# Gated RWKV time mixing followed by a top-8 mixture-of-experts feed-forward layer

A Trainium2 kernel in raw Bass, and a series of changes to it. Each change is traced through the code, then its result is given.

The first four sequences pass through normalisation, the decayed scans and routing in the `wide` buffers, seven of which lie in the late halves of `w_hi` and `w_lo`; the other twelve pass singly through the `one` buffers, mostly while experts are computed. The expert work is 16 steps of 6 units, each unit taking 128 of the 3072 expert rows over 512 tokens, with weights and activations split into high and low F16 parts. Tensor issues `gate_up` two units ahead of `down`, Scalar applies Silu and rounds the high parts, Vector multiplies, and Pool forms the low parts. `ps_acc` collects one group of four sequences, and `evacuate` adds it into `xT`, which SP stores. Counting semaphores order all of it; `Chain.link` also orders dependent Vector instructions against each other.

## The inputs

The reference program's inputs, by name, type and shape:

~~~text
x: float32 [16, 128, 256]
ctx_2048: float32 [16, 128, 256]
g_xattn: float32 [1]
g_ffn: float32 [1]
L0_xattn_time_decay: float32 [256]
L0_xattn_time_first: float32 [256]
L0_ffn_gate_weight: float32 [32, 256]
L0_ffn_gate_up_proj: float32 [32, 192, 256]
L0_ffn_down_proj: float32 [32, 256, 96]
L0_ffn_layer_alpha: float32 []
~~~

## The kernel

This version passes the check below.

~~~python
from contextlib import ExitStack
import concourse.bass as bass
from concourse import mybir
F32 = mybir.dt.float32
F16 = mybir.dt.float16
BF16 = mybir.dt.bfloat16
ALU = mybir.AluOpType
ACT = mybir.ActivationFunctionType
AX = mybir.AxisListType.X
P = 128
B, T, C = 16, 128, 256
KH = C // P
NTOK = B * T
BG = 4
GTOK = BG * T
NG = B // BG
NE, TOPK, INTER = 32, 8, 96
TAU = 0.05
NJ = NE * INTER // P
WT_COLS = 2 * KH * P + C
UPS = 6
SPG = NJ // UPS
NSTEP = NG * SPG
EPS = 1e-5
NEG = -1e38
WSCALE = 64.0
XSCALE = 256.0
GU_UNSCALE = 1.0 / (WSCALE * XSCALE)
CREDIT = 3
HEAD_LINKS, TAIL_LINKS = 14, 27
class Chain:
    def __init__(self, eng, sem, base):
        self.eng, self.sem, self.base, self.n = eng, sem, base, 0
    def link(self, ins):
        self.n += 1
        ins.then_inc(self.sem, 1)
        self.eng.wait_ge(self.sem, self.base + self.n)
def rwkv_moe_kernel(nc, x, xt, ctx, params, gate_wt, weights, out):
    with ExitStack() as st:
        def sb(name, shape, dt):
            return st.enter_context(nc.sbuf_tensor(name, shape, dt))
        def sem(name):
            return st.enter_context(nc.semaphore(name))
        w_hi = sb("w_hi", [P, NJ * WT_COLS], F16)
        w_lo = sb("w_lo", [P, NJ * WT_COLS], F16)
        w_stage = sb("w_stage", [P, 3, WT_COLS], F32)
        x_nat = sb("x_nat", [P, B, C], F32)
        xT = sb("xT", [P, KH, NTOK], F32)
        ctxT = sb("ctxT", [P, KH, NTOK], F32)
        xn_hi = sb("xn_hi", [P, KH, NTOK], F16)
        xn_lo = sb("xn_lo", [P, KH, NTOK], F16)
        combT = sb("combT", [3 * NE, NTOK], BF16)
        expert_of = sb("expert_of", [3 * NE, NE, INTER], BF16)
        hidden = sb("hidden", [P, 3, GTOK], F32)
        h_hi = sb("h_hi", [P, 3, GTOK], F16)
        h_lo = sb("h_lo", [P, 3, GTOK], F16)
        par = sb("par", [P, 8], F32)
        gate_w = sb("gate_w", [P, KH, NE], F32)
        ident = sb("ident", [P, P], F32)
        ident16 = sb("ident16", [P, P], BF16)
        zeros16 = sb("zeros16", [P, P], F16)
        ones32 = sb("ones32", [P, NE], F32)
        decay = sb("decay", [P, KH], F32)
        tg = sb("tg", [P, 4], F32)
        halfpow = sb("halfpow", [P, BG], F32)
        class Work:
            pass
        def make_work(nb, take, tag):
            w = Work()
            w.nb, w.S = nb, KH * nb
            S = w.S
            w.k = take([P, S, T + 1])
            w.pp = take([P, S, T + 1])
            w.dec = take([P, S, T + 1])
            w.kv = take([P, S, T + 1])
            w.aa = take([P, S, T + 1])
            w.bb = take([P, S, T + 1])
            w.e12 = take([P, 2 * S, T])
            w.e34 = sb(f"e34{tag}", [P, 2 * S, T + 1], F32)[:]
            w.t2 = sb(f"t2{tag}", [P, S, T], F32)[:]
            w.xn = x_nat[:, 0:BG, :] if nb == BG else sb(f"xn{tag}", [P, 1, C], F32)[:]
            w.x2 = None if nb == BG else sb(f"x2{tag}", [P, S, T], F32)[:]
            w.xf = w.e12 if nb == BG else sb(f"xf{tag}", [P, S, T], F32)[:]
            for name, cols in (("st", 6), ("mv", 2), ("ve", 1), ("rs", 1), ("nt", 1), ("st2", 6), ("mv2", 2),
                               ("ve2", 1), ("rs2", 1), ("nt2", 1), ("lg", NE), ("v8", 8), ("nmx", 1), ("E", NE), ("e8", 8),
                               ("left", NE), ("s8", 1), ("r8", 1), ("vn", NE), ("act", NE), ("mem", NE),
                               ("any", 1), ("tgt", 1), ("eq", NE), ("cs", NE), ("wg", NE), ("ws", 1), ("rw", 1),
                               ("c", NE), ("res", NE)):
                setattr_(w, name, sb(name + tag, [P, nb, cols], F32)[:])
            w.c3 = sb(f"c3{tag}", [P, nb, 3, NE], BF16)[:]
            return w
        def setattr_(w, name, value):
            w.__dict__[name] = value
        late = {0: [w_hi, NJ // 2 * WT_COLS], 1: [w_lo, NJ // 2 * WT_COLS]}
        def take_late(shape):
            n = shape[1] * shape[2]
            for key in (0, 1):
                buf, at = late[key]
                if at + 2 * n <= NJ * WT_COLS:
                    late[key][1] = at + 2 * n
                    return buf[:, at:at + 2 * n].bitcast(F32).rearrange("p (s t) -> p s t", s=shape[1])
            raise ValueError("the startup's buffers don't fit")
        counter = [0]
        def take_own(shape):
            counter[0] += 1
            return sb(f"work{counter[0]}", shape, F32)[:]
        wide = make_work(BG, take_late, "_w")
        one = make_work(1, take_own, "_1")
        ps_gu = st.enter_context(nc.psum_tensor("ps_gu", [P, 2, 2, GTOK], F32))
        ps_acc = st.enter_context(nc.psum_tensor("ps_acc", [P, KH, GTOK], F32))
        ps_cb = st.enter_context(nc.psum_tensor("ps_cb", [P, GTOK], F32))
        ps_misc = st.enter_context(nc.psum_tensor("ps_misc", [P, GTOK], F32))
        gu_flat = ps_gu[:].rearrange("p a b n -> p (a b n)")
        wide.ps_kT = gu_flat[:, 0:KH * GTOK].rearrange("p (s t) -> p s t", t=T)
        wide.ps_nat = gu_flat[:, KH * GTOK:2 * KH * GTOK].rearrange("p (b c) -> p b c", c=C)
        wide.ps_xnT = wide.ps_kT
        wide.ps_lg = ps_cb[:, 0:BG * NE].rearrange("p (b e) -> p b e", e=NE)
        wide.ps_cT = ps_misc[:].bitcast(BF16)[0:3 * NE, 0:BG * T].rearrange("p (b t) -> p b t", t=T)
        one.ps_kT = ps_misc[:, C:2 * C].rearrange("p (s t) -> p s t", t=T)
        one.ps_nat = ps_misc[:, 0:C].rearrange("p (b c) -> p b c", c=C)
        one.ps_xnT = ps_misc[:, 0:C].rearrange("p (s t) -> p s t", t=T)
        one.ps_lg = ps_misc[:, 0:NE].rearrange("p (b e) -> p b e", e=NE)
        one.ps_cT = ps_misc[:].bitcast(BF16)[0:3 * NE, 0:T].rearrange("p (b t) -> p b t", t=T)
        x0_loaded = sem("x0_loaded")
        xrest_loaded = sem("xrest_loaded")
        w_loaded = [sem(f"w_loaded{i}") for i in range(3)]
        passed = sem("passed")
        consts_ready = sem("consts_ready")
        pool_step = sem("pool_step")
        pads_ready = sem("pads_ready")
        decay_exp = sem("decay_exp")
        wh_ready = sem("wh_ready")
        ws_ready = sem("ws_ready")
        w_ready = sem("w_ready")
        head_step = sem("head_step")
        var1_ready, rs1_ready, xn1_ready = sem("var1_ready"), sem("rs1_ready"), sem("xn1_ready")
        kT_ready, k_ready = sem("kT_ready"), sem("k_ready")
        d34_ready, d12_ready, e34_ready, e12_ready = (sem(n) for n in ("d34_ready", "d12_ready", "e34_ready", "e12_ready"))
        kv_ready, t2_ready, x2_ready = sem("kv_ready"), sem("t2_ready"), sem("x2_ready")
        x2_stored = sem("x2_stored")
        tail_step = sem("tail_step")
        nat_ready, var2_ready, rs2_ready, xn2_ready = (sem(n) for n in ("nat_ready", "var2_ready", "rs2_ready", "xn2_ready"))
        xnT_ready, xf_ready, xh_ready, xl_ready = (sem(n) for n in ("xnT_ready", "xf_ready", "xh_ready", "xl_ready"))
        lg_ready, nmx_ready, exp_ready, c3_ready = (sem(n) for n in ("lg_ready", "nmx_ready", "exp_ready", "c3_ready"))
        lg_taken = sem("lg_taken")
        cT_ready, comb_ready = sem("cT_ready"), sem("comb_ready")
        gu_done = sem("gu_done")
        cb_done = sem("cb_done")
        silu_ready = sem("silu_ready")
        prod_ready = sem("prod_ready")
        h_ready = sem("h_ready")
        hh_ready = sem("hh_ready")
        hl_ready = sem("hl_ready")
        down_done = sem("down_done")
        evac_ready = sem("evac_ready")
        out_done = sem("out_done")
        block = st.enter_context(nc.Block())
        def lone_wait(eng):
            eng.sem_inc(passed, 1)
        @block.sync
        def _(sp):
            for j in range(NJ):
                if j >= 3:
                    sp.wait_ge(w_ready, j - 2)
                sp.dma_start(w_stage[:, j % 3, :], weights[j]).then_inc(w_loaded[j % 3], 16)
                if j == 2:
                    for g in range(1, NG):
                        sp.dma_start(x_nat[:, BG * g:BG * g + BG, :],
                                     x[BG * g:BG * g + BG].rearrange("b t c -> t b c")).then_inc(xrest_loaded, 16)
                        sp.dma_start(xT[:, :, bass.ts(g, GTOK)], xt[g]).then_inc(xrest_loaded, 16)
                        sp.dma_start(ctxT[:, :, bass.ts(g, GTOK)], ctx[g]).then_inc(xrest_loaded, 16)
            for g in range(NG):
                sp.wait_ge(evac_ready, g + 1)
                sp.dma_start(out[g], xT[:, :, bass.ts(g, GTOK)]).then_inc(out_done, 16)
            sp.wait_ge(out_done, 16 * NG)
        def weight_high(act, j, slot, arrivals):
            act.wait_ge(w_loaded[slot], 16 * arrivals)
            nc.scalar.activation(w_hi[:, bass.ds(j * WT_COLS, WT_COLS)], w_stage[:, slot, :], ACT.Copy,
                                 scale=WSCALE).then_inc(wh_ready, 1)
        def head_act_k(act, w, ci):
            act.wait_ge(kT_ready, ci + 1)
            act.wait_ge(d34_ready, ci)
            nc.scalar.copy(w.k[:, :, 1:], w.ps_kT).then_inc(k_ready, 1)
        def head_act_exp(act, w, ci):
            act.wait_ge(d34_ready, ci + 1)
            nc.scalar.activation(w.e34[:, :, 1:], w.e34[:, :, 1:], ACT.Exp).then_inc(e34_ready, 1)
            act.wait_ge(d12_ready, ci + 1)
            nc.scalar.activation(w.e12, w.e12, ACT.Exp).then_inc(e12_ready, 1)
        def tail_act_x(act, w, b, ci):
            act.wait_ge(xnT_ready, ci + 1)
            act.wait_ge(xl_ready, ci)
            nc.scalar.activation(w.xf[:, 0:w.S, :], w.ps_xnT, ACT.Copy, scale=XSCALE).then_inc(xf_ready, 1)
            act.wait_ge(xf_ready, ci + 1)
            for kh in range(KH):
                last = nc.scalar.copy(xn_hi[:, kh, bass.ds(b * T, w.nb * T)],
                                      w.xf[:, kh * w.nb:(kh + 1) * w.nb, :].rearrange("p s t -> p (s t)"))
            last.then_inc(xh_ready, 1)
        def tail_act_exp(act, w, ci):
            act.wait_ge(nmx_ready, ci + 1)
            for i in range(w.nb):
                last = nc.scalar.activation(w.E[:, i, :], w.lg[:, i, :], ACT.Exp, bias=w.nmx[:, i, :])
            last.then_inc(exp_ready, 1)
        def tail_act_comb(act, w, b, ci):
            act.wait_ge(cT_ready, ci + 1)
            nc.scalar.copy(combT[:, bass.ds(b * T, w.nb * T)], w.ps_cT.rearrange("p b t -> p (b t)")).then_inc(comb_ready, 1)
        def unit_act_silu(act, n, s):
            act.wait_ge(gu_done, n + 1)
            act.wait_ge(hl_ready, n - 2 + CREDIT)
            nc.scalar.activation(hidden[:, s % 3, :], ps_gu[:, s % 2, 0, :], ACT.Silu,
                                 scale=GU_UNSCALE).then_inc(silu_ready, 1)
        def unit_act_high(act, n, s):
            act.wait_ge(h_ready, n + 1 + CREDIT)
            act.wait_ge(down_done, n - 2 + CREDIT)
            nc.scalar.copy(h_hi[:, s % 3, :], hidden[:, s % 3, :]).then_inc(hh_ready, 1)
        @block.scalar
        def _(act):
            act.dma_start(par[:], params).then_inc(x0_loaded, 16)
            act.dma_start(x_nat[:, 0:BG, :], x[0:BG].rearrange("b t c -> t b c")).then_inc(x0_loaded, 16)
            act.dma_start(xT[:, :, 0:GTOK], xt[0]).then_inc(x0_loaded, 16)
            act.dma_start(ctxT[:, :, 0:GTOK], ctx[0]).then_inc(x0_loaded, 16)
            act.dma_start(gate_w[:], gate_wt).then_inc(x0_loaded, 16)
            act.wait_ge(x0_loaded, 5 * 16)
            nc.scalar.activation(decay[:], par[:, 0:2], ACT.Exp)
            nc.scalar.activation(tg[:, 0:2], par[:, 4:6], ACT.Tanh).then_inc(decay_exp, 1)
            for j in range(3):
                weight_high(act, j, j % 3, j // 3 + 1)
            head_act_k(act, wide, 0)
            head_act_exp(act, wide, 0)
            for j in range(3, UPS):
                weight_high(act, j, j % 3, j // 3 + 1)
            tail_act_x(act, wide, 0, 0)
            tail_act_exp(act, wide, 0)
            tail_act_comb(act, wide, 0, 0)
            head_act_k(act, one, 1)
            head_act_exp(act, one, 1)
            def step(t, prep, tail, head):
                b = t + BG
                ci = t + 1
                for s in range(UPS):
                    n = UPS * t + s
                    unit_act_silu(act, n, s)
                    if prep:
                        weight_high(act, (t + 1) * UPS + s, s % 3, (t + 1) * 2 + s // 3 + 1)
                    unit_act_high(act, n, s)
                    if tail and s == 1:
                        tail_act_x(act, one, b, ci)
                    if tail and s == 2:
                        tail_act_exp(act, one, ci)
                    if head and s == 3:
                        head_act_k(act, one, ci + 1)
                    if head and s == 4:
                        head_act_exp(act, one, ci + 1)
                    if tail and s == 3:
                        tail_act_comb(act, one, b, ci)
            with act.Fori(0, SPG - 1) as t:
                step(t, True, True, True)
            with act.Fori(SPG - 1, NSTEP - SPG - 1) as t:
                step(t, False, True, True)
            step(NSTEP - SPG - 1, False, True, False)
            with act.Fori(NSTEP - SPG, NSTEP) as t:
                step(t, False, False, False)
        def weight_low(pool, j, slot, arrivals):
            pool.wait_ge(w_loaded[slot], 16 * arrivals)
            pool.wait_ge(wh_ready, j + 1)
            lone_wait(pool)
            nc.gpsimd.tensor_scalar(w_stage[:, slot, :], w_stage[:, slot, :], WSCALE, None, ALU.mult).then_inc(ws_ready, 1)
            pool.wait_ge(ws_ready, j + 1)
            lone_wait(pool)
            col = bass.ds(j * WT_COLS, WT_COLS)
            nc.gpsimd.tensor_tensor(w_lo[:, col], w_stage[:, slot, :], w_hi[:, col], ALU.subtract).then_inc(w_ready, 1)
        def rsqrt_pool(pool, ve, rs, ready, done, ci):
            pool.wait_ge(ready, ci + 1)
            nc.gpsimd.tensor_tensor(rs, ve, halfpow[:, 0:ve.shape[1]].unsqueeze(2), ALU.pow).then_inc(done, 1)
        def head_pool_v(pool, w, b, ci):
            S = w.S
            v = ctxT[:, :, bass.ds(b * T, w.nb * T)]
            pool.wait_ge(e34_ready, ci + 1)
            lone_wait(pool)
            for kh in range(KH):
                vk = v[:, kh, :].rearrange("p (s t) -> p s t", t=T)
                seg = slice(kh * w.nb, (kh + 1) * w.nb)
                last = nc.gpsimd.tensor_tensor(w.kv[:, seg, 1:], w.e34[:, S + seg.start:S + seg.stop, 1:], vk, ALU.mult)
            last.then_inc(kv_ready, 1)
            pool.wait_ge(e12_ready, ci + 1)
            lone_wait(pool)
            for kh in range(KH):
                vk = v[:, kh, :].rearrange("p (s t) -> p s t", t=T)
                seg = slice(kh * w.nb, (kh + 1) * w.nb)
                last = nc.gpsimd.tensor_tensor(w.t2[:, seg, :], w.e12[:, S + seg.start:S + seg.stop, :], vk, ALU.mult)
            last.then_inc(t2_ready, 1)
        def head_pool_store(pool, w, b, ci):
            pool.wait_ge(x2_ready, ci + 1)
            lone_wait(pool)
            nc.gpsimd.tensor_copy(xT[:, :, bass.ds(b * T, T)], w.x2).then_inc(x2_stored, 1)
        def tail_pool_x(pool, w, b, ci):
            pool.wait_ge(xh_ready, ci + 1)
            lone_wait(pool)
            for kh in range(KH):
                col = bass.ds(b * T, w.nb * T)
                last = nc.gpsimd.tensor_tensor(xn_lo[:, kh, col],
                                               w.xf[:, kh * w.nb:(kh + 1) * w.nb, :].rearrange("p s t -> p (s t)"),
                                               xn_hi[:, kh, col], ALU.subtract)
            last.then_inc(xl_ready, 1)
        def unit_pool_low(pool, n, s):
            pool.wait_ge(hh_ready, n + 1)
            nc.gpsimd.tensor_tensor(h_lo[:, s % 3, :], hidden[:, s % 3, :], h_hi[:, s % 3, :],
                                    ALU.subtract).then_inc(hl_ready, 1)
        @block.gpsimd
        def _(pool):
            pool.sem_inc(hl_ready, CREDIT)
            nc.gpsimd.memset(halfpow[:], -0.5)
            nc.gpsimd.memset(ident[:], 0.0)
            nc.gpsimd.memset(ident16[:], 0.0)
            nc.gpsimd.memset(zeros16[:], 0.0)
            nc.gpsimd.memset(ones32[:], 1.0)
            nc.gpsimd.memset(expert_of[:], 0.0).then_inc(pool_step, 1)
            pool.wait_ge(pool_step, 1)
            for m in (ident, ident16):
                last = nc.gpsimd.affine_select(out=m[:], in_=m[:], compare_op=ALU.not_equal, fill=1.0, base=0,
                                               pattern=[[-1, P]], channel_multiplier=1)
            last.then_inc(consts_ready, 1)
            for part in range(3):
                nc.gpsimd.affine_select(out=expert_of[:], in_=expert_of[:], compare_op=ALU.not_equal,
                                        fill=GU_UNSCALE, base=-part * NE, pattern=[[-1, NE], [0, INTER]],
                                        channel_multiplier=1).then_inc(pool_step, 1)
                pool.wait_ge(pool_step, part + 2)
            pool.sem_inc(consts_ready, 1)
            rsqrt_pool(pool, wide.ve, wide.rs, var1_ready, rs1_ready, 0)
            for j in range(3):
                weight_low(pool, j, j % 3, j // 3 + 1)
            head_pool_v(pool, wide, 0, 0)
            rsqrt_pool(pool, wide.ve2, wide.rs2, var2_ready, rs2_ready, 0)
            for j in range(3, UPS):
                weight_low(pool, j, j % 3, j // 3 + 1)
            tail_pool_x(pool, wide, 0, 0)
            rsqrt_pool(pool, one.ve, one.rs, var1_ready, rs1_ready, 1)
            head_pool_v(pool, one, BG, 1)
            def step(t, prep, tail, head):
                b = t + BG
                ci = t + 1
                for s in range(UPS):
                    n = UPS * t + s
                    unit_pool_low(pool, n, s)
                    if prep:
                        weight_low(pool, (t + 1) * UPS + s, s % 3, (t + 1) * 2 + s // 3 + 1)
                    if tail and s == 0:
                        head_pool_store(pool, one, b, ci)
                        rsqrt_pool(pool, one.ve2, one.rs2, var2_ready, rs2_ready, ci)
                    if tail and s == 1:
                        tail_pool_x(pool, one, b, ci)
                    if head and s == 1:
                        rsqrt_pool(pool, one.ve, one.rs, var1_ready, rs1_ready, ci + 1)
                    if head and s == 4:
                        head_pool_v(pool, one, b + 1, ci + 1)
            with pool.Fori(0, SPG - 1) as t:
                step(t, True, True, True)
            with pool.Fori(SPG - 1, NSTEP - SPG - 1) as t:
                step(t, False, True, True)
            step(NSTEP - SPG - 1, False, True, False)
            with pool.Fori(NSTEP - SPG, NSTEP) as t:
                step(t, False, False, False)
        def stats(ch, src, w, st_, mv, ve, ready):
            for i in range(w.nb):
                last = nc.vector.bn_stats(st_[:, i, :], src(i))
            ch.link(last)
            lone_wait(ch.eng)
            for i in range(w.nb):
                last = nc.vector.bn_aggr(mv[:, i, :], st_[:, i, :])
            ch.link(last)
            nc.vector.tensor_scalar(ve, mv[:, :, 1:2], EPS, None, ALU.add).then_inc(ready, 1)
        def normalise(dve, ch, src, dst, w, mv, ve, rs, nt, pooled, ci, done):
            dve.wait_ge(pooled, ci + 1)
            ch.link(nc.vector.tensor_tensor(nt, ve, rs, ALU.mult))
            ch.link(nc.vector.tensor_tensor(nt, nt, rs, ALU.mult))
            ch.link(nc.vector.tensor_scalar(nt, nt, -0.5, 1.5, ALU.mult, ALU.add))
            ch.link(nc.vector.tensor_tensor(rs, nt, rs, ALU.mult))
            for i in range(w.nb):
                last = nc.vector.tensor_scalar(dst(i), src(i), mv[:, i, 0:1], rs[:, i, :], ALU.subtract, ALU.mult)
            last.then_inc(done, 1)
        def head_chain(dve, ci):
            return Chain(dve, head_step, HEAD_LINKS * ci)
        def tail_chain(dve, ci):
            return Chain(dve, tail_step, TAIL_LINKS * ci)
        def head_dve_stats(dve, ch, w, b, ci):
            stats(ch, lambda i: x_nat[:, b + i, :] if isinstance(b, int) else x_nat[:, bass.ds(b, 1), :].rearrange("p a c -> p (a c)"),
                  w, w.st, w.mv, w.ve, var1_ready)
        def head_dve_norm(dve, ch, w, b, ci):
            dve.wait_ge(kT_ready, ci)
            normalise(dve, ch, lambda i: x_nat[:, b + i, :] if isinstance(b, int) else x_nat[:, bass.ds(b, 1), :].rearrange("p a c -> p (a c)"),
                      lambda i: w.xn[:, i, :], w, w.mv, w.ve, w.rs, w.nt, rs1_ready, ci, xn1_ready)
        def head_dve_max(dve, ch, w, ci):
            S, nb = w.S, w.nb
            dve.wait_ge(k_ready, ci + 1)
            ch.link(nc.vector.tensor_tensor_scan(w.pp.rearrange("p s t -> p (s t)"), w.dec.rearrange("p s t -> p (s t)"),
                                                 w.k.rearrange("p s t -> p (s t)"), NEG, ALU.add, ALU.max))
            key, before, after = w.k[:, :, 1:], w.pp[:, :, 0:T], w.pp[:, :, 1:]
            dve.wait_ge(e12_ready, ci)
            for kh in range(KH):
                seg = slice(kh * nb, (kh + 1) * nb)
                nc.vector.scalar_tensor_tensor(w.e34[:, seg, 1:], before[:, seg, :], decay[:, kh:kh + 1],
                                               after[:, seg, :], ALU.add, ALU.subtract)
            nc.vector.tensor_tensor(w.e34[:, S:, 1:], key, after, ALU.subtract).then_inc(d34_ready, 1)
            for kh in range(KH):
                seg = slice(kh * nb, (kh + 1) * nb)
                last = nc.vector.scalar_tensor_tensor(w.e12[:, S + seg.start:S + seg.stop, :], key[:, seg, :],
                                                      par[:, 2 + kh:3 + kh], before[:, seg, :], ALU.add, ALU.subtract)
            ch.link(last)
            ch.link(nc.vector.tensor_scalar(w.e12[:, 0:S, :], w.e12[:, S:, :], -1.0, 0.0, ALU.mult, ALU.min))
            nc.vector.tensor_scalar(w.e12[:, S:, :], w.e12[:, S:, :], 0.0, None, ALU.min).then_inc(d12_ready, 1)
        def head_dve_scan(dve, ch, w, ci):
            flat = lambda a: a.rearrange("p s t -> p (s t)")
            dve.wait_ge(e34_ready, ci + 1)
            nc.vector.tensor_tensor_scan(flat(w.bb), flat(w.e34[:, 0:w.S, :]), flat(w.e34[:, w.S:, :]), 0.0,
                                         ALU.mult, ALU.add)
            dve.wait_ge(kv_ready, ci + 1)
            ch.link(nc.vector.tensor_tensor_scan(flat(w.aa), flat(w.e34[:, 0:w.S, :]), flat(w.kv), 0.0,
                                                 ALU.mult, ALU.add))
        def head_dve_out(dve, ch, w, b, ci):
            dve.wait_ge(e12_ready, ci + 1)
            S = w.S
            e1, e2 = w.e12[:, 0:S, :], w.e12[:, S:, :]
            den, num = w.bb[:, :, 0:T], w.aa[:, :, 0:T]
            nc.vector.tensor_tensor(den, den, e1, ALU.mult)
            ch.link(nc.vector.tensor_tensor(num, num, e1, ALU.mult))
            nc.vector.tensor_tensor(den, den, e2, ALU.add)
            dve.wait_ge(t2_ready, ci + 1)
            ch.link(nc.vector.tensor_tensor(num, num, w.t2, ALU.add))
            ch.link(nc.vector.reciprocal(den, den))
            ch.link(nc.vector.tensor_tensor(num, num, den, ALU.mult))
            if w.x2 is not None:
                dve.wait_ge(nat_ready, ci)
                dve.wait_ge(x2_stored, ci - 1)
            for kh in range(KH):
                v = xT[:, kh, bass.ds(b * T, w.nb * T)].rearrange("p (s t) -> p s t", t=T)
                dst = v if w.x2 is None else w.x2[:, kh * w.nb:(kh + 1) * w.nb, :]
                last = nc.vector.scalar_tensor_tensor(dst, num[:, kh * w.nb:(kh + 1) * w.nb, :], tg[:, 0:1], v,
                                                      ALU.mult, ALU.add)
            last.then_inc(x2_ready, 1)
            assert ch.n <= HEAD_LINKS, ch.n
            if ch.n < HEAD_LINKS:
                dve.sem_inc(head_step, HEAD_LINKS - ch.n)
        def tail_dve_stats(dve, ch, w, ci):
            dve.wait_ge(nat_ready, ci + 1)
            stats(ch, lambda i: w.ps_nat[:, i, :], w, w.st2, w.mv2, w.ve2, var2_ready)
        def tail_dve_norm(dve, ch, w, ci):
            dve.wait_ge(xnT_ready, ci)
            dst = (lambda i: w.t2.rearrange("p s t -> p (s t)")[:, i * C:(i + 1) * C])
            normalise(dve, ch, lambda i: w.ps_nat[:, i, :], dst, w, w.mv2, w.ve2, w.rs2, w.nt2, rs2_ready, ci, xn2_ready)
        def tail_dve_logits(dve, ch, w, ci):
            dve.wait_ge(lg_ready, ci + 1)
            nc.vector.tensor_scalar(w.lg, w.ps_lg, 1.0 / XSCALE, None, ALU.mult).then_inc(lg_taken, 1)
            dve.wait_ge(lg_taken, ci + 1)
            lone_wait(dve)
            for i in range(w.nb):
                last = nc.vector.max(w.v8[:, i, :], w.lg[:, i, :])
            ch.link(last)
            nc.vector.tensor_scalar(w.nmx, w.v8[:, :, 0:1], -1.0, None, ALU.mult).then_inc(nmx_ready, 1)
        def tail_dve_route(dve, ch, w, ci):
            nbs = range(w.nb)
            dve.wait_ge(exp_ready, ci + 1)
            lone_wait(dve)
            for i in nbs:
                last = nc.vector.max(w.e8[:, i, :], w.E[:, i, :])
            ch.link(last)
            lone_wait(dve)
            for i in nbs:
                last = nc.vector.match_replace(w.left[:, i, :], w.e8[:, i, :], w.E[:, i, :], -1.0)
            nc.vector.reduce_sum(w.s8, w.e8, AX)
            ch.link(nc.vector.tensor_scalar(w.tgt, w.e8[:, :, 0:1], tg[:, 2:3], None, ALU.mult))
            nc.vector.tensor_scalar(w.mem, w.left, 0.0, None, ALU.is_lt)
            ch.link(nc.vector.scalar_tensor_tensor(w.tgt, w.e8[:, :, 7:8], tg[:, 3:4], w.tgt, ALU.mult, ALU.add))
            ch.link(nc.vector.reciprocal(w.r8, w.s8))
            for i in nbs:
                last = nc.vector.tensor_scalar(w.vn[:, i, :], w.E[:, i, :], w.r8[:, i, :], None, ALU.mult)
            ch.link(last)
            ch.link(nc.vector.tensor_scalar(w.act, w.vn, par[:, 6:7], TAU, ALU.mult, ALU.is_ge))
            nc.vector.tensor_tensor(w.act, w.act, w.mem, ALU.mult)
            for i in nbs:
                last = nc.vector.scalar_tensor_tensor(w.eq[:, i, :], w.E[:, i, :], w.tgt[:, i, :], w.mem[:, i, :],
                                                      ALU.is_equal, ALU.mult)
            ch.link(last)
            nc.vector.reduce_max(w.any, w.act, AX)
            for i in nbs:
                last = nc.vector.tensor_tensor_scan(w.cs[:, i, :], ones32[:], w.eq[:, i, :], 0.0, ALU.mult, ALU.add)
            ch.link(last)
            ch.link(nc.vector.scalar_tensor_tensor(w.eq, w.cs, 1.0, w.eq, ALU.is_equal, ALU.mult))
            ch.link(nc.vector.tensor_scalar(w.any, w.any, -1.0, 1.0, ALU.mult, ALU.add))
            for i in nbs:
                last = nc.vector.scalar_tensor_tensor(w.act[:, i, :], w.eq[:, i, :], w.any[:, i, :], w.act[:, i, :],
                                                      ALU.mult, ALU.max)
            ch.link(last)
            ch.link(nc.vector.tensor_tensor(w.wg, w.vn, w.act, ALU.mult))
            ch.link(nc.vector.reduce_sum(w.ws, w.wg, AX))
            ch.link(nc.vector.tensor_scalar(w.ws, w.ws, 1e-12, None, ALU.max))
            ch.link(nc.vector.reciprocal(w.rw, w.ws))
            for i in nbs:
                last = nc.vector.tensor_scalar(w.c[:, i, :], w.wg[:, i, :], w.rw[:, i, :], None, ALU.mult)
            ch.link(last)
            dve.wait_ge(cT_ready, ci)
            ch.link(nc.vector.tensor_copy(w.c3[:, :, 0, :], w.c))
            ch.link(nc.vector.tensor_tensor(w.res, w.c, w.c3[:, :, 0, :], ALU.subtract))
            ch.link(nc.vector.tensor_copy(w.c3[:, :, 1, :], w.res))
            nc.vector.tensor_tensor(w.c3[:, :, 2, :], w.res, w.c3[:, :, 1, :], ALU.subtract).then_inc(c3_ready, 1)
            assert ch.n <= TAIL_LINKS, ch.n
            if ch.n < TAIL_LINKS:
                dve.sem_inc(tail_step, TAIL_LINKS - ch.n)
        def unit_dve(dve, n, s):
            dve.wait_ge(silu_ready, n + 1)
            nc.vector.tensor_tensor(hidden[:, s % 3, :], hidden[:, s % 3, :], ps_gu[:, s % 2, 1, :],
                                    ALU.mult).then_inc(prod_ready, 1)
            dve.wait_ge(prod_ready, n + 1 + CREDIT)
            dve.wait_ge(cb_done, n + 1)
            nc.vector.tensor_tensor(hidden[:, s % 3, :], hidden[:, s % 3, :], ps_cb[:], ALU.mult).then_inc(h_ready, 1)
        def evacuate(dve, g):
            dve.wait_ge(down_done, NJ * (g + 1) + CREDIT)
            if not (isinstance(g, int) and g == 0):
                dve.wait_ge(x2_stored, BG * g)
            for m in range(KH):
                v = xT[:, m, bass.ts(g, GTOK)]
                last = nc.vector.scalar_tensor_tensor(v, ps_acc[:, m, :], tg[:, 1:2], v, ALU.mult, ALU.add)
            last.then_inc(evac_ready, 1)
        @block.vector
        def _(dve):
            dve.sem_inc(prod_ready, CREDIT)
            dve.sem_inc(h_ready, CREDIT)
            for w in (wide, one):
                nc.vector.memset(w.k[:, :, 0:1], NEG)
                nc.vector.memset(w.kv[:, :, 0:1], 0.0)
                nc.vector.memset(w.e34[:, :, 0:1], 0.0)
            nc.vector.memset(one.dec, 0.0)
            nc.vector.memset(wide.dec, 0.0).then_inc(pads_ready, 1)
            dve.wait_ge(decay_exp, 1)
            dve.wait_ge(pads_ready, 1)
            nc.vector.tensor_scalar(tg[:, 1:2], tg[:, 1:2], 1.0 / WSCALE, None, ALU.mult)
            nc.vector.tensor_scalar(tg[:, 2:3], par[:, 6:7], 0.0, None, ALU.is_ge)
            nc.vector.tensor_scalar(tg[:, 3:4], par[:, 6:7], 0.0, None, ALU.is_lt)
            nc.vector.tensor_scalar(decay[:], decay[:], -1.0, None, ALU.mult).then_inc(pads_ready, 1)
            dve.wait_ge(pads_ready, 2)
            for w in (wide, one):
                for kh in range(KH):
                    seg = w.dec[:, kh * w.nb:(kh + 1) * w.nb, :]
                    last = nc.vector.tensor_scalar(seg, seg, decay[:, kh:kh + 1], None, ALU.add)
            last.then_inc(pads_ready, 1)
            dve.wait_ge(pads_ready, 3)
            for w in (wide, one):
                last = nc.vector.memset(w.dec[:, :, 0:1], 2 * NEG)
            last.then_inc(pads_ready, 1)
            dve.wait_ge(pads_ready, 4)
            ch = head_chain(dve, 0)
            head_dve_stats(dve, ch, wide, 0, 0)
            head_dve_norm(dve, ch, wide, 0, 0)
            head_dve_max(dve, ch, wide, 0)
            head_dve_scan(dve, ch, wide, 0)
            head_dve_out(dve, ch, wide, 0, 0)
            ct = tail_chain(dve, 0)
            tail_dve_stats(dve, ct, wide, 0)
            dve.wait_ge(xrest_loaded, 9 * 16)
            ch = head_chain(dve, 1)
            head_dve_stats(dve, ch, one, BG, 1)
            tail_dve_norm(dve, ct, wide, 0)
            tail_dve_logits(dve, ct, wide, 0)
            tail_dve_route(dve, ct, wide, 0)
            head_dve_norm(dve, ch, one, BG, 1)
            head_dve_max(dve, ch, one, 1)
            head_dve_scan(dve, ch, one, 1)
            head_dve_out(dve, ch, one, BG, 1)
            def step(t, evac, tail, head):
                b = t + BG
                ci = t + 1
                ct, ch = tail_chain(dve, ci), head_chain(dve, ci + 1)
                for s in range(UPS):
                    unit_dve(dve, UPS * t + s, s)
                    if evac and s == 0:
                        evacuate(dve, t // SPG - 1)
                    if tail and s == 0:
                        tail_dve_stats(dve, ct, one, ci)
                    if head and s == 0:
                        head_dve_stats(dve, ch, one, b + 1, ci + 1)
                    if tail and s == 1:
                        tail_dve_norm(dve, ct, one, ci)
                    if head and s == 1:
                        head_dve_norm(dve, ch, one, b + 1, ci + 1)
                    if tail and s == 2:
                        tail_dve_logits(dve, ct, one, ci)
                    if head and s == 3:
                        head_dve_max(dve, ch, one, ci + 1)
                    if tail and s == 3:
                        tail_dve_route(dve, ct, one, ci)
                    if head and s == 4:
                        head_dve_scan(dve, ch, one, ci + 1)
                    if head and s == 5:
                        head_dve_out(dve, ch, one, b + 1, ci + 1)
            for g in range(NG - 1):
                step(SPG * g, g > 0, True, True)
                last_full = SPG * g + SPG - (g == NG - 2)
                with dve.Fori(SPG * g + 1, last_full) as t:
                    step(t, False, True, True)
            step(NSTEP - SPG - 1, False, True, False)
            step(NSTEP - SPG, True, False, False)
            with dve.Fori(NSTEP - SPG + 1, NSTEP) as t:
                step(t, False, False, False)
            evacuate(dve, NG - 1)
        def head_pe_keys(pe, w, ci):
            pe.wait_ge(xn1_ready, ci + 1)
            pe.wait_ge(lg_taken, ci)
            pe.wait_ge(k_ready, ci)
            for i in range(w.nb):
                for kh in range(KH):
                    last = nc.tensor.transpose(w.ps_kT[:, kh * w.nb + i, :], w.xn[:, i, kh * P:(kh + 1) * P], ident[:])
            last.then_inc(kT_ready, 1)
        def tail_pe_natural(pe, w, b, ci):
            pe.wait_ge(x2_ready, ci + 1)
            pe.wait_ge(comb_ready, ci)
            for i in range(w.nb):
                for kh in range(KH):
                    src = xT[:, kh, (b + i) * T:(b + i + 1) * T] if w.x2 is None else w.x2[:, kh, :]
                    last = nc.tensor.transpose(w.ps_nat[:, i, kh * P:(kh + 1) * P], src, ident[:])
            last.then_inc(nat_ready, 1)
        def tail_pe_normalised(pe, w, ci):
            pe.wait_ge(xn2_ready, ci + 1)
            nat = w.t2.rearrange("p s t -> p (s t)")
            for i in range(w.nb):
                for kh in range(KH):
                    last = nc.tensor.transpose(w.ps_xnT[:, kh * w.nb + i, :],
                                               nat[:, i * C + kh * P:i * C + (kh + 1) * P], ident[:])
            last.then_inc(xnT_ready, 1)
        def tail_pe_logits(pe, w, ci):
            pe.wait_ge(xf_ready, ci + 1)
            for i in range(w.nb):
                for kh in range(KH):
                    last = nc.tensor.matmul(w.ps_lg[:, i, :], w.xf[:, kh * w.nb + i, :], gate_w[:, kh, :],
                                            start=(kh == 0), stop=(kh == KH - 1))
            last.then_inc(lg_ready, 1)
        def tail_pe_comb(pe, w, ci, keys):
            pe.wait_ge(c3_ready, ci + 1)
            if keys:
                pe.wait_ge(k_ready, ci + 2)
            for i in range(w.nb):
                last = nc.tensor.transpose(w.ps_cT[:, i, :], w.c3[:, i, :, :].rearrange("p a e -> p (a e)"), ident16[:])
            last.then_inc(cT_ready, 1)
        def gate_up(pe, n, par_, j, g):
            pe.wait_ge(prod_ready, n - 1 + CREDIT)
            for gu in range(2):
                for kh in range(KH):
                    col = bass.ds(j * WT_COLS + (kh * 2 + gu) * P, P)
                    tok = bass.ds(g * GTOK, GTOK)
                    for i, (w, xx) in enumerate(((w_hi, xn_hi), (w_hi, xn_lo), (w_lo, xn_hi))):
                        last = nc.tensor.matmul(ps_gu[:, par_, gu, :], w[:, col], xx[:, kh, tok],
                                                start=(kh == 0 and i == 0), stop=(kh == KH - 1 and i == 2))
            last.then_inc(gu_done, 1)
        def spread(pe, n, j, g):
            pe.wait_ge(h_ready, n + CREDIT)
            nc.tensor.matmul(ps_cb[:], expert_of[:].rearrange("p e i -> p (e i)")[:, bass.ds(j * P, P)],
                             combT[:, bass.ds(g * GTOK, GTOK)], start=True, stop=True).then_inc(cb_done, 1)
        def down(pe, n, s, j, last_of_group):
            pe.wait_ge(hl_ready, n + 1 + CREDIT)
            for m in range(KH):
                col = bass.ds(j * WT_COLS + 2 * KH * P + m * P, P)
                for i, (w, h) in enumerate(((w_hi, h_hi), (w_hi, h_lo), (w_lo, h_hi))):
                    last = nc.tensor.matmul(ps_acc[:, m, :], w[:, col], h[:, s % 3, :], start=False,
                                            stop=last_of_group and i == 2, skip_group_check=True)
            last.then_inc(down_done, 1)
        def open_group(pe, g):
            if not (isinstance(g, int) and g == 0):
                pe.wait_ge(evac_ready, g)
            for m in range(KH):
                nc.tensor.matmul(ps_acc[:, m, :], zeros16[:], xn_hi[:, 0, 0:GTOK], start=True, stop=False,
                                 skip_group_check=True)
        @block.tensor
        def _(pe):
            pe.sem_inc(down_done, CREDIT)
            pe.wait_ge(consts_ready, 1)
            head_pe_keys(pe, wide, 0)
            tail_pe_natural(pe, wide, 0, 0)
            tail_pe_normalised(pe, wide, 0)
            tail_pe_logits(pe, wide, 0)
            tail_pe_comb(pe, wide, 0, False)
            pe.wait_ge(comb_ready, 1)
            head_pe_keys(pe, one, 1)
            pe.wait_ge(consts_ready, 2)
            for n in range(2):
                if n == 0:
                    pe.wait_ge(xl_ready, 1)
                    pe.wait_ge(comb_ready, 1)
                pe.wait_ge(w_ready, n + 1)
                gate_up(pe, n, n, n, 0)
                spread(pe, n, n, 0)
            def step(t, fresh, tail, head, units_left):
                b = t + BG
                ci = t + 1
                for s in range(UPS):
                    n = UPS * t + s
                    t2, s2 = (t, s + 2) if s < UPS - 2 else (t + 1, s + 2 - UPS)
                    j2 = UPS * (t2 % SPG) + s2
                    g2 = t2 // SPG
                    if s < units_left:
                        if s == UPS - 2:
                            pe.wait_ge(xl_ready, BG * g2 + 1)
                            pe.wait_ge(comb_ready, BG * g2 + 1)
                        if fresh:
                            pe.wait_ge(w_ready, n + 3)
                        gate_up(pe, n + 2, s % 2, j2, g2)
                    if tail and s == 0:
                        tail_pe_natural(pe, one, b, ci)
                    if tail and s == 1:
                        tail_pe_normalised(pe, one, ci)
                    if tail and s == 2:
                        tail_pe_logits(pe, one, ci)
                    if head and s == 2:
                        head_pe_keys(pe, one, ci + 1)
                    if tail and s == 3:
                        tail_pe_comb(pe, one, ci, head)
                    down(pe, n, s, UPS * (t % SPG) + s, s == UPS - 1)
                    if s < units_left:
                        spread(pe, n + 2, j2, g2)
            open_group(pe, 0)
            with pe.Fori(0, SPG - 1) as t:
                step(t, True, True, True, UPS)
            step(SPG - 1, False, True, True, UPS)
            for g in range(1, NG - 1):
                open_group(pe, g)
                with pe.Fori(SPG * g, SPG * (g + 1) - (g == NG - 2)) as t:
                    step(t, False, True, True, UPS)
            step(NSTEP - SPG - 1, False, True, False, UPS)
            open_group(pe, NG - 1)
            with pe.Fori(NSTEP - SPG, NSTEP - 1) as t:
                step(t, False, False, False, UPS)
            step(NSTEP - 1, False, False, False, UPS - 2)
def kernel(x, ctx_2048, g_xattn, g_ffn, L0_xattn_time_decay, L0_xattn_time_first, L0_ffn_gate_weight,
           L0_ffn_gate_up_proj, L0_ffn_down_proj, L0_ffn_layer_alpha):
    import numpy as np
    import concourse.bacc as bacc
    from concourse.bass_utils import run_bass_kernel_spmd
    def transposed(a):
        a = np.asarray(a).reshape(NG, GTOK, KH, P)
        return np.ascontiguousarray(a.transpose(0, 3, 2, 1))
    def per_channel(v):
        return np.asarray(v).reshape(KH, P).T
    def everywhere(v):
        return np.broadcast_to(np.asarray(v).reshape(1, 1), (P, 1))
    params = np.ascontiguousarray(np.concatenate(
        [per_channel(L0_xattn_time_decay), per_channel(L0_xattn_time_first), everywhere(g_xattn), everywhere(g_ffn),
         everywhere(L0_ffn_layer_alpha), everywhere(L0_ffn_layer_alpha)], axis=1))
    gate_up = np.asarray(L0_ffn_gate_up_proj).reshape(NE, 2, INTER, KH, P)
    gate_up = gate_up.transpose(1, 0, 2, 3, 4).reshape(2, NJ, P, KH, P)
    gate_up = gate_up.transpose(1, 4, 3, 0, 2).reshape(NJ, P, 2 * KH * P)
    down = np.asarray(L0_ffn_down_proj).transpose(0, 2, 1).reshape(NJ, P, C)
    weights = np.ascontiguousarray(np.concatenate([gate_up, down], axis=2))
    gate_wt = np.ascontiguousarray(np.asarray(L0_ffn_gate_weight).reshape(NE, KH, P).transpose(2, 1, 0))
    arrays = {"in_x": np.ascontiguousarray(x), "in_xt": transposed(x), "in_ctx": transposed(ctx_2048),
              "in_params": params, "in_gate": gate_wt, "in_weights": weights}
    nc = bacc.Bacc("TRN2", target_bir_lowering=False, num_devices=1)
    args = [nc.dram_tensor(name, a.shape, mybir.dt.from_np(a.dtype), kind="ExternalInput").ap()
            for name, a in arrays.items()]
    args.append(nc.dram_tensor("out_y", (NG, P, KH, GTOK), F32, kind="ExternalOutput").ap())
    rwkv_moe_kernel(nc, *args)
    r = run_bass_kernel_spmd(nc, [arrays], core_ids=[0])
    y = r.results[0]["out_y"]
    return y.transpose(0, 3, 2, 1).reshape(B, T, C)
~~~

## The check

Each version is built for the chip and then run in the instruction-level simulator with its race detector on. The run must end, and the outputs must be finite and agree with the reference within bounds. A version can fail by a data race (a PSUM bank conflict among them), a semaphore race, a deadlock, NaN or inf, wrong values, a read of memory that it has not written, or a refusal by the build. The simulator fills memory that was never written with NaN and refuses most reads of bytes that still belong to an earlier tile.

## Change 1, to the kernel above

~~~diff
--- before.py
+++ after.py
@@ -64,33 +64,31 @@
         tg = sb("tg", [P, 4], F32)
         halfpow = sb("halfpow", [P, BG], F32)
         class Work:
-            pass
-        def make_work(nb, take, tag):
-            w = Work()
-            w.nb, w.S = nb, KH * nb
-            S = w.S
-            w.k = take([P, S, T + 1])
-            w.pp = take([P, S, T + 1])
-            w.dec = take([P, S, T + 1])
-            w.kv = take([P, S, T + 1])
-            w.aa = take([P, S, T + 1])
-            w.bb = take([P, S, T + 1])
-            w.e12 = take([P, 2 * S, T])
-            w.e34 = sb(f"e34{tag}", [P, 2 * S, T + 1], F32)[:]
-            w.t2 = sb(f"t2{tag}", [P, S, T], F32)[:]
-            w.xn = x_nat[:, 0:BG, :] if nb == BG else sb(f"xn{tag}", [P, 1, C], F32)[:]
-            w.x2 = None if nb == BG else sb(f"x2{tag}", [P, S, T], F32)[:]
-            w.xf = w.e12 if nb == BG else sb(f"xf{tag}", [P, S, T], F32)[:]
-            for name, cols in (("st", 6), ("mv", 2), ("ve", 1), ("rs", 1), ("nt", 1), ("st2", 6), ("mv2", 2),
-                               ("ve2", 1), ("rs2", 1), ("nt2", 1), ("lg", NE), ("v8", 8), ("nmx", 1), ("E", NE), ("e8", 8),
-                               ("left", NE), ("s8", 1), ("r8", 1), ("vn", NE), ("act", NE), ("mem", NE),
-                               ("any", 1), ("tgt", 1), ("eq", NE), ("cs", NE), ("wg", NE), ("ws", 1), ("rw", 1),
-                               ("c", NE), ("res", NE)):
-                setattr_(w, name, sb(name + tag, [P, nb, cols], F32)[:])
-            w.c3 = sb(f"c3{tag}", [P, nb, 3, NE], BF16)[:]
-            return w
-        def setattr_(w, name, value):
-            w.__dict__[name] = value
+            def __init__(self, nb, take, tag):
+                def small(name, cols):
+                    return sb(name + tag, [P, nb, cols], F32)[:]
+                self.nb, self.S = nb, KH * nb
+                S = self.S
+                self.k, self.pp, self.dec = take([P, S, T + 1]), take([P, S, T + 1]), take([P, S, T + 1])
+                self.kv, self.aa, self.bb = take([P, S, T + 1]), take([P, S, T + 1]), take([P, S, T + 1])
+                self.e12 = take([P, 2 * S, T])
+                self.e34 = sb(f"e34{tag}", [P, 2 * S, T + 1], F32)[:]
+                self.t2 = sb(f"t2{tag}", [P, S, T], F32)[:]
+                self.xn = x_nat[:, 0:BG, :] if nb == BG else sb(f"xn{tag}", [P, 1, C], F32)[:]
+                self.x2 = None if nb == BG else sb(f"x2{tag}", [P, S, T], F32)[:]
+                self.xf = self.e12 if nb == BG else sb(f"xf{tag}", [P, S, T], F32)[:]
+                self.st, self.mv, self.ve = small("st", 6), small("mv", 2), small("ve", 1)
+                self.rs, self.nt = small("rs", 1), small("nt", 1)
+                self.st2, self.mv2, self.ve2 = small("st2", 6), small("mv2", 2), small("ve2", 1)
+                self.rs2, self.nt2 = small("rs2", 1), small("nt2", 1)
+                self.lg, self.v8, self.nmx = small("lg", NE), small("v8", 8), small("nmx", 1)
+                self.E, self.e8, self.left = small("E", NE), small("e8", 8), small("left", NE)
+                self.s8, self.r8, self.vn = small("s8", 1), small("r8", 1), small("vn", NE)
+                self.act, self.mem, self.any = small("act", NE), small("mem", NE), small("any", 1)
+                self.tgt, self.eq, self.cs = small("tgt", 1), small("eq", NE), small("cs", NE)
+                self.wg, self.ws, self.rw = small("wg", NE), small("ws", 1), small("rw", 1)
+                self.c, self.res = small("c", NE), small("res", NE)
+                self.c3 = sb(f"c3{tag}", [P, nb, 3, NE], BF16)[:]
         late = {0: [w_hi, NJ // 2 * WT_COLS], 1: [w_lo, NJ // 2 * WT_COLS]}
         def take_late(shape):
             n = shape[1] * shape[2]
@@ -104,8 +102,8 @@
         def take_own(shape):
             counter[0] += 1
             return sb(f"work{counter[0]}", shape, F32)[:]
-        wide = make_work(BG, take_late, "_w")
-        one = make_work(1, take_own, "_1")
+        wide = Work(BG, take_late, "_w")
+        one = Work(1, take_own, "_1")
         ps_gu = st.enter_context(nc.psum_tensor("ps_gu", [P, 2, 2, GTOK], F32))
         ps_acc = st.enter_context(nc.psum_tensor("ps_acc", [P, KH, GTOK], F32))
         ps_cb = st.enter_context(nc.psum_tensor("ps_cb", [P, GTOK], F32))
~~~

The change replaces `make_work` and `setattr_` with a constructor on `Work` that allocates the buffers and assigns them as attributes. Two things are to be checked: whether the `take` calls keep the shapes and order that place the wide buffers in the late halves of `w_hi` and `w_lo`, and whether every field read later exists with its former shape, dtype and unique buffer name.

`WT_COLS` is 768 and `NJ` is 24, so `w_hi` and `w_lo` have 18432 F16 columns each and `take_late` starts at column 9216. Python evaluates a tuple from left to right, so the calls still come as `k`, `pp`, `dec`, `kv`, `aa`, `bb`, `e12`. The six buffers of `[P, 8, 129]` take 2064 F16 columns each: four end at 17472 in `w_hi`, and two end at 13344 in `w_lo`. `e12` takes 4096, does not fit behind 17472, and ends at 17440 in `w_lo`. The placement is unchanged.

The old loop listed 30 names; the constructor makes 30 `small` calls with the same names and column counts in the same order, each `sb(name + tag, [P, nb, cols], F32)[:]`. The tags `_w` and `_1` keep the names apart. `e34`, `t2`, `xn`, `x2`, `xf` and the BF16 `c3` keep their expressions, with `self` in place of `w`. The `ps_` views are still set on `wide` and `one` afterwards, so every field read later exists.

Verdict: it passes the check.

Result: the version passed the check.

## Change 2, to the kernel above

~~~diff
--- before.py
+++ after.py
@@ -156,7 +156,7 @@
         out_done = sem("out_done")
         block = st.enter_context(nc.Block())
         def lone_wait(eng):
-            eng.sem_inc(passed, 1)
+            eng.wait_ge(consts_ready, 1)
         @block.sync
         def _(sp):
             for j in range(NJ):
~~~

The change makes `lone_wait` wait for `consts_ready` to reach 1 instead of incrementing `passed`. Two things are to be checked: whether `consts_ready` reaches 1 without depending on any instruction behind a `lone_wait` on Pool or Vector, and whether the wait in front of each `lone_wait` still orders every instruction after it, such as the `w_lo` subtraction in `weight_low`.

The first count of `consts_ready` comes from Pool's `affine_select` into `ident16`. In front of it stand six memsets and `pool.wait_ge(pool_step, 1)`, whose count comes from the `expert_of` memset. None of these lies behind a `lone_wait`: Pool's first one is in `weight_low`, after `pool.sem_inc(consts_ready, 1)`, and nothing Pool does before that awaits Vector's `stats`, apart from `rsqrt_pool`, which also comes after the count. No line lowers the semaphore, so once it is at 1 every `lone_wait` passes.

In `weight_low` the scaling of `w_stage` carries `.then_inc(ws_ready, 1)`, one count per `j`, and `pool.wait_ge(ws_ready, j + 1)` still stands in front of `lone_wait`. The stream now passes two waits before the `w_lo` subtraction, and the first still demands the scaled slot; `wh_ready` was awaited earlier for `w_hi`. Where several instructions follow, as in `stats`, the first is behind both waits and the others are behind it in a strict FIFO queue. `passed` had no waiter, so its missing counts hold nothing back.

Verdict: it passes the check.

Result: the version passed the check.

## Change 3, to the kernel above

~~~diff
--- before.py
+++ after.py
@@ -569,9 +569,9 @@
                 ci = t + 1
                 ct, ch = tail_chain(dve, ci), head_chain(dve, ci + 1)
                 for s in range(UPS):
+                    if evac and s == 1:
+                        evacuate(dve, t // SPG - 1)
                     unit_dve(dve, UPS * t + s, s)
-                    if evac and s == 0:
-                        evacuate(dve, t // SPG - 1)
                     if tail and s == 0:
                         tail_dve_stats(dve, ct, one, ci)
                     if head and s == 0:
~~~

The change moves the `evacuate` call in Vector's `step` from just after unit 0 to just before unit 1, behind the `tail_dve_stats` and `head_dve_stats` calls of `s == 0`. Two things are to be checked: whether `evacuate`'s update of `xT` stays ordered after the `head_pool_store` writes to those columns, and whether the `nat_ready` count awaited in `tail_dve_stats` can arrive before `evac_ready` releases `open_group`.

`evacuate` carries its own wait, `dve.wait_ge(x2_stored, BG * g)`, and `head_pool_store` adds one count per sequence from sequence 4 on. For `g` 1 the count of 4 covers sequences 4 to 7. For `g` 0 no Pool store touches the columns, since `wide` has `x2` None and Vector writes `xT` itself. The move leaves this order intact.

`SPG` is 4, so the first step with `evac` is `t` 4, where `ci` is 5. Unit 24 was fed by the `gate_up` and `spread` of Tensor's step 3, so its `unit_dve` passes. Next Vector meets `tail_dve_stats`, which waits for `nat_ready` 6. Tensor has finished `tail_pe_natural` for `ci` 0 to 4, which makes 5. The sixth lies in Tensor's step 4, and in front of that step stands `open_group(pe, g)` with `g` 1, waiting for `evac_ready` 1. That count is 0: its first source, `evacuate` for group 0, now stands at `s == 1`, behind `tail_dve_stats`. Vector waits for Tensor and Tensor for Vector, a deadlock.

Verdict: it deadlocks.

Result: the version deadlocked.

~~~text
DeadlockException: Deadlock detected!
simulate(): machine quiescent with 11 timeline(s) still parked — deadlock:
  Core 0: DVE waits for PE, PE waits for DVE.
  The program has branches, so an instruction said to be still to come may never run.
  Core 0: DVE is stuck at I-1695 (BNStats, kernel.py:364): nat_ready (Sem128) is 5 and must be >= 6. PE I-3627 (Matmult, kernel.py:617) would add 1, but comes 28 instructions after I-3558, where PE is stuck; 2 more instructions would add to it.
  Core 0: PE is stuck at I-3558 (Matmult, kernel.py:667): evac_ready (Sem151) is 0 and must be >= 1. DVE I-1709 (TensorScalarPtr, kernel.py:520) would add 1, but comes 9 instructions after I-1695, where DVE is stuck; 3 more instructions would add to it.
[cut]
~~~
